# A change to a kernel

A Trainium2 kernel in Tile for eight cores. Each change is traced through the code before it is run; then its result is given, and at the end why.

## The inputs

From the reference program:

~~~python
kernel_name = 'mk_adj_preln_d4_adj_r2_b3a1ae'
~~~

The reference program's inputs, by name, type and shape, before any split over the cores:

~~~text
x: bfloat16 [16, 512, 64]
adj: bfloat16 [16, 512, 512]
L0_gnn_weight: bfloat16 [4, 1, 64, 64]
L0_gnn_bias: bfloat16 [1, 1, 64]
L1_gnn_enc_w: bfloat16 [64, 128]
L1_gnn_enc_b: bfloat16 [128]
L1_gnn_a1_wv: bfloat16 [128, 128]
L1_gnn_a1_bv: bfloat16 [128]
L1_gnn_a1_wk: bfloat16 [128, 128]
L1_gnn_a1_bk: bfloat16 [128]
L1_gnn_a1_wq: bfloat16 [128, 128]
L1_gnn_a1_bq: bfloat16 [128]
L1_gnn_a2_wv: bfloat16 [128, 128]
L1_gnn_a2_bv: bfloat16 [128]
L1_gnn_a2_wk: bfloat16 [128, 128]
L1_gnn_a2_bk: bfloat16 [128]
L1_gnn_a2_wq: bfloat16 [128, 128]
L1_gnn_a2_bq: bfloat16 [128]
L1_gnn_m_w1: bfloat16 [256, 128]
L1_gnn_m_b1: bfloat16 [128]
L1_gnn_m_w2: bfloat16 [128, 128]
L1_gnn_m_b2: bfloat16 [128]
L1_gnn_m_w3: bfloat16 [128, 64]
L1_gnn_m_b3: bfloat16 [64]
L2_gnn_kernel: bfloat16 [64, 64]
~~~

## The kernel

This version passes the check below.

~~~python
from concourse import mybir
F32 = mybir.dt.float32
BF16 = mybir.dt.bfloat16
I32 = mybir.dt.int32
ACT = mybir.ActivationFunctionType
ALU = mybir.AluOpType
AX = mybir.AxisListType
NB = 2
T = 4
C = 64
NEG = 9000000000000000.0
EPS = 1e-05
BIG = 3.0e38
SAFE_LO, SAFE_HI = 1.0e-30, 1.0e30
def input_shard_spec():
    cores = ("core_a", "core_b", "hbm")
    return {"x": (cores, None, None), "adj": (cores, None, None)}
def kernel(tc, ins, outs):
    nc = tc.nc
    import concourse.bass as bass
    from contextlib import ExitStack
    out = outs[0]
    V, A, G, PE = nc.vector, nc.scalar, nc.gpsimd, nc.tensor
    with ExitStack() as ctx:
        const = ctx.enter_context(tc.sbuf_pool(name="const", bufs=1))
        work = ctx.enter_context(tc.sbuf_pool(name="work", bufs=2))
        deep = ctx.enter_context(tc.sbuf_pool(name="deep", bufs=8))
        ps_s = ctx.enter_context(tc.psum_pool(name="ps_s", bufs=4))
        ps_g = ctx.enter_context(tc.psum_pool(name="ps_g", bufs=4))
        def psS():
            return ps_s.tile([128, 512], F32, name="ps")
        def psG():
            return ps_g.tile([128, 512], F32, name="pg")
        x0 = const.tile([128, NB, T, C], BF16, name="x0")
        adj_t = const.tile([128, NB, T, 512], BF16, name="adj")
        adj = [adj_t[:, b] for b in range(NB)]
        h1_t = const.tile([128, NB, 512], BF16, name="h1")
        x1b_t = const.tile([128, NB, T, C], F32, name="x1b")
        x2_t = const.tile([128, NB, T, C], F32, name="x2")
        nc.sync.dma_start(out=x0[:], in_=ins["x"].rearrange("b (p t) c -> p b t c", t=T))
        for b in range(NB):
            src = ins["adj"][b].rearrange("(p t) m -> p t m", t=T)
            nc.sync.dma_start(out=adj[b][:, 0:2, :], in_=src[:, 0:2, :])
            if b == 0:
                w0 = const.tile([C + 1, 4, C], BF16, name="w0")
                nc.sync.dma_start(out=w0[0:C], in_=ins["L0_gnn_weight"].rearrange("k o c d -> c (k o) d"))
            nc.scalar.dma_start(out=adj[b][:, 2:4, :], in_=src[:, 2:4, :])
        dma = nc.sync.dma_start
        head = ExitStack()
        ENG = mybir.EngineType
        head.enter_context(tc.manual_schedule(engines={ENG.PE, ENG.Activation, ENG.DVE, ENG.Pool}))
        ident = const.tile([128, 128], BF16, name="ident")
        V.memset(ident[:], 0.0)
        V.memset(w0[C:C + 1], 0.0)
        dma(out=w0[C:C + 1, 0, :], in_=ins["L0_gnn_bias"][0])
        G.affine_select(
            out=ident[:], in_=ident[:], compare_op=ALU.not_equal, fill=1.0, base=0,
            pattern=[[-1, 128]], channel_multiplier=1,
        )
        ones = const.tile([128, 512], BF16, name="ones")
        V.memset(ones[:], 1.0)
        nhalf = const.tile([128, T], F32, name="nhalf")
        V.memset(nhalf[:], -0.5)
        eps = const.tile([128, 1], F32, name="eps")
        V.memset(eps[:], EPS)
        encw = const.tile([C + 1, 128], BF16, name="encw")
        dma(out=encw[0:C, :], in_=ins["L1_gnn_enc_w"][:, :])
        dma(out=encw[C:C + 1, :], in_=ins["L1_gnn_enc_b"][:].unsqueeze(0))
        def wload(name, src, rows, cols):
            w = const.tile([128, cols], BF16, name=name)
            dma(out=w[0:rows, :], in_=src)
            return w
        att_w = []
        bcol = const.tile([128, 8], BF16, name="bcol")
        bv = const.tile([128, 2, 128], BF16, name="bv")
        V.memset(bv[:], 0.0)
        for i, l in enumerate(("a1", "a2")):
            dma(out=bcol[:, 2 * i:2 * i + 1], in_=ins[f"L1_gnn_{l}_bq"][:].unsqueeze(1))
            dma(out=bcol[:, 2 * i + 1:2 * i + 2], in_=ins[f"L1_gnn_{l}_bk"][:].unsqueeze(1))
            wq = wload(f"wq{l}", ins[f"L1_gnn_{l}_wq"][:, :], 128, 128)
            wk = wload(f"wk{l}", ins[f"L1_gnn_{l}_wk"][:, :], 128, 128)
            wv = wload(f"wv{l}", ins[f"L1_gnn_{l}_wv"][:, :], 128, 128)
            dma(out=bv[0:1, i, :], in_=ins[f"L1_gnn_{l}_bv"][:].unsqueeze(0))
            att_w.append((wq, wk, wv))
        dma(out=bcol[:, 4:5], in_=ins["L1_gnn_m_b1"][:].unsqueeze(1))
        dma(out=bcol[:, 5:6], in_=ins["L1_gnn_m_b2"][:].unsqueeze(1))
        m1 = const.tile([128, 2, 128], BF16, name="m1")
        dma(out=m1[:], in_=ins["L1_gnn_m_w1"].rearrange("(a k) d -> k a d", a=2))
        m2 = wload("m2", ins["L1_gnn_m_w2"][:, :], 128, 128)
        m3 = wload("m3", ins["L1_gnn_m_w3"][:, :], 128, C)
        b3 = const.tile([128, 1, C], BF16, name="b3")
        dma(out=b3[:, 0, :], in_=ins["L1_gnn_m_b3"][:].unsqueeze(0).broadcast_to([128, C]))
        l2w = const.tile([C + 1, C], BF16, name="l2w")
        V.memset(l2w[C:C + 1, :], 0.0)
        dma(out=l2w[0:C, :], in_=ins["L2_gnn_kernel"][:, :])
        warm = const.tile([128, 1], F32, name="warm")
        A.activation(out=warm[:], in_=eps[:], func=ACT.Sqrt)
        def bc(col, n=C):
            return col.unsqueeze(2).broadcast_to([col.shape[0], col.shape[1], n])
        combos = ([(3, -4)], [(2, 2), (3, 12)], [(1, -1), (2, -4), (3, -9)], [(0, 1), (1, 1), (2, 1), (3, 1)])
        mult = {1: ident}
        for f in (-4, 2, 12, -1, -9):
            mult[f] = const.tile([C + 1, C + 1], BF16, name=f"ident_{f}".replace("-", "m"))
            V.tensor_scalar(out=mult[f][:], in0=ident[0:C + 1, 0:C + 1], scalar1=float(f), scalar2=None, op0=ALU.mult)
        v0 = const.tile([C + 1, 4, C], BF16, name="v0")
        bcolf = const.tile([128, 6], F32, name="bcolf")
        def stats(x, n, name):
            st = work.tile([128, n, 6], F32, name=f"st{name}")
            mv = work.tile([128, n, 2], F32, name=f"mv{name}")
            for t in range(n):
                V.bn_stats(out=st[:, t, :], in_=x[t])
            for t in range(n):
                V.bn_aggr(out=mv[:, t, :], in_=st[:, t, :])
            return mv
        def inv_sqrt(src, n, name, bias=0.0):
            o = work.tile([128, n], F32, name=f"sd{name}")
            i = work.tile([128, n], F32, name=f"isd{name}")
            A.activation(out=o[:], in_=src, func=ACT.Sqrt, bias=bias)
            V.reciprocal(i[:], o[:])
            return i
        st = [dict() for _ in range(NB + 1)]
        kept = {}
        def fixed(name, shape, dt):
            if name not in kept:
                kept[name] = const.tile(shape, dt, name=name)
            return kept[name]
        hp0, hp1, hp2 = ([const.tile([128, T, C + 1], BF16, name=f"hp{i}_{b}") for b in range(NB)] for i in range(3))
        for b in range(NB):
            V.memset(hp0[b][:, :, C:C + 1], 1.0)
            V.memset(hp1[b][:, :, C:C + 1], 1.0)
            V.memset(hp2[b][:, :, C:C + 1], 0.0)
        def ln0_stats(b):
            st[b]["st0"] = s0 = work.tile([128, T, 6], F32, name="st0")
            for t in range(T):
                V.bn_stats(out=s0[:, t, :], in_=x0[:, b, t, :])
        def ln0_aggr(b):
            S = st[b]
            S["mv0"] = mv = work.tile([128, T, 2], F32, name="mv0")
            for t in range(T):
                V.bn_aggr(out=mv[:, t, :], in_=S["st0"][:, t, :])
            S["sd0"] = sd = work.tile([128, T], F32, name="sd0")
            A.activation(out=sd[:], in_=mv[:, :, 1], func=ACT.Sqrt, bias=eps[:])
        def ln0_center(b):
            S = st[b]
            S["xc0"] = xc = work.tile([128, T, C], F32, name="xc0")
            V.tensor_tensor(out=xc[:], in0=x0[:, b], in1=bc(S["mv0"][:, :, 0]), op=ALU.subtract)
        def ln0_scale(b):
            S = st[b]
            rstd = work.tile([128, T], F32, name="rstd0")
            V.reciprocal(rstd[:], S["sd0"][:])
            V.scalar_tensor_tensor(out=hp0[b][:, :, 0:C], in0=S["xc0"][:], scalar=0.0, in1=bc(rstd[:]), op0=ALU.max, op1=ALU.mult)
        def gt_half(b, half):
            GT = st[b]["GT"]
            av = adj[b][:].rearrange("p t (q s) -> p t s q", s=T)
            pt = psS()
            ptv = pt[:].bitcast(BF16)
            for mt in range(T):
                for j in range(2):
                    i = 2 * mt + j
                    PE.transpose(ptv[:, i * 128:(i + 1) * 128], av[:, 2 * half + j, mt, :], ident[:])
            pv = ptv.rearrange("p (m q) -> p m q", m=T)
            sl = slice(half * 256, half * 256 + 256)
            V.tensor_copy(out=GT[:, 0:2, sl], in_=pv[:, 0:2])
            A.activation(out=GT[:, 2:4, sl], in_=pv[:, 2:4], func=ACT.Copy)
        def hv_trans(b):
            pt = psG()
            ptv = pt[:].bitcast(BF16)
            for t in range(T):
                PE.transpose(ptv[0:C + 1, t * 128:(t + 1) * 128], hp0[b][:, t, :], ident[:])
            S = st[b]
            S["hT0"] = hT = work.tile([C + 1, T, 128], BF16, name="hT0")
            A.activation(out=hT[:].rearrange("c t q -> c (t q)"), in_=ptv[0:C + 1, 0:512], func=ACT.Copy)
        def hv(b):
            S = st[b]
            S["P"] = []
            for i in range(2):
                p = psG()
                for t in range(T):
                    PE.matmul(p[:, t * 128:(t + 1) * 128], lhsT=S["hT0"][:, t, :],
                              rhs=v0[:, 2 * i:2 * i + 2, :].rearrange("c k d -> c (k d)"), start=True, stop=True)
                S["P"].append(p[:].rearrange("p (t k d) -> p k t d", t=T, k=2))
        def degree(b):
            S = st[b]
            GT = S["GT"]
            pr = psS()
            for mt in range(T):
                for nt in range(T):
                    PE.matmul(pr[:, nt:nt + 1], lhsT=GT[:, mt, nt * 128:(nt + 1) * 128], rhs=ones[:, 0:1],
                              start=(mt == 0 and nt == 0), stop=(mt == T - 1), skip_group_check=True)
            S["rinv"] = rinv = const.tile([128, T], F32, name=f"rinv{b}")
            S["rs"] = rs = const.tile([128, T], F32, name=f"rs{b}")
            S["d"] = d = const.tile([128, T], F32, name=f"d{b}")
            A.activation(out=rs[:], in_=pr[:, 0:T], func=ACT.Sqrt)
            V.reciprocal(rinv[:], pr[:, 0:T])
            S["rg"] = rg = const.tile([128, T], F32, name=f"rg{b}")
            V.tensor_scalar(out=rg[:], in0=pr[:, 0:T], scalar1=1.0, scalar2=None, op0=ALU.add)
            V.reciprocal(d[:], rs[:])
        def guard(b):
            rg = st[b]["rg"]
            np_ = const.tile([128, T], F32, name=f"np{b}")
            V.tensor_scalar(out=np_[:], in0=rg[:], scalar1=0.0, scalar2=BIG, op0=ALU.is_le, op1=ALU.mult)
            V.scalar_tensor_tensor(out=rg[:], in0=np_[:], scalar=BIG, in1=rg[:], op0=ALU.mult, op1=ALU.add)
            st[b]["d2"] = d2 = const.tile([128, T], F32, name=f"d2_{b}")
            G.tensor_tensor(out=d2[:], in0=rg[:], in1=nhalf[:], op=ALU.pow)
        def cheb0(b):
            S = st[b]
            S["w"] = w = work.tile([128, T, C], BF16, name=f"chw{b}")
            S["pk"] = pk = const.tile([128, 2, T, C], BF16, name=f"pk{b}")
            S["xb"] = xb = const.tile([128, T, C], F32, name=f"xb{b}")
            V.tensor_tensor(out=w[:], in0=S["P"][0][:, 0], in1=bc(S["d"][:]), op=ALU.mult)
            V.tensor_tensor(out=pk[:, 0], in0=S["P"][0][:, 1], in1=bc(S["rs"][:]), op=ALU.mult)
            p1 = work.tile([128, 2, T, C], F32, name="p1")
            A.activation(out=p1[:], in_=S["P"][1], func=ACT.Copy)
            G.tensor_tensor(out=pk[:, 1], in0=p1[:, 0], in1=bc(S["rs"][:]), op=ALU.mult)
            G.tensor_tensor(out=xb[:], in0=p1[:, 1], in1=x0[:, b], op=ALU.add)
        def spread(p, GT, rhs, first):
            for mt in range(T):
                for nt in range(T):
                    PE.matmul(p[:, nt * C:(nt + 1) * C], lhsT=GT[:, mt, nt * 128:(nt + 1) * 128], rhs=rhs[:, mt, 0:C],
                              start=(first and mt == 0 and nt == 0), stop=(mt == T - 1), skip_group_check=True)
        def cheb_step(b, k):
            S = st[b]
            p = psS()
            if k > 0:
                PE.matmul(p[:, 0:T * C], lhsT=ident[:], rhs=S["pk"][:, 2 - k].rearrange("p t c -> p (t c)"),
                          start=True, stop=False, skip_group_check=True)
            spread(p, S["GT"], S["w"], k == 0)
            pv = p[:, 0:T * C].rearrange("p (t c) -> p t c", t=T)
            if k > 0:
                w = work.tile([128, T, C], BF16, name=f"chw{b}")
                V.tensor_tensor(out=w[:], in0=pv, in1=bc(S["rinv"][:]), op=ALU.mult)
                S["w"] = w
            else:
                S["x1"] = x1 = const.tile([128, T, C], F32, name=f"x1_{b}")
                for t in range(T):
                    V.scalar_tensor_tensor(
                        out=x1[:, t, :], in0=pv[:, t, :], scalar=S["d"][:, t:t + 1], in1=S["xb"][:, t, :],
                        op0=ALU.mult, op1=ALU.add)
        def norm(b, x, name, with_rg=False):
            mv = stats([x[:, t, :] for t in range(T)], T, name)
            if with_rg:
                ve = work.tile([128, T], F32, name=f"ve{name}")
                V.scalar_tensor_tensor(out=ve[:], in0=mv[:, :, 1], scalar=EPS, in1=st[b]["rg"][:], op0=ALU.add, op1=ALU.mult)
                return mv, inv_sqrt(ve[:], T, name)
            return mv, inv_sqrt(mv[:, :, 1], T, name, eps[:])
        def norm_relu(b, x, name, dst):
            mv, rstd = norm(b, x, name)
            xc = work.tile([128, T, C], F32, name=f"xc{name}")
            V.tensor_tensor(out=xc[:], in0=x[:], in1=bc(mv[:, :, 0]), op=ALU.subtract)
            V.scalar_tensor_tensor(out=dst, in0=xc[:], scalar=0.0, in1=bc(rstd[:]), op0=ALU.max, op1=ALU.mult)
        def transposed(h, name, eng):
            pt = psG()
            ptv = pt[:].bitcast(BF16)
            for t in range(T):
                PE.transpose(ptv[0:C + 1, t * 128:(t + 1) * 128], h[:, t, :], ident[:])
            hT = work.tile([C + 1, 512], BF16, name=name)
            if eng is A:
                A.activation(out=hT[:], in_=ptv[0:C + 1, 0:512], func=ACT.Copy)
            else:
                V.tensor_copy(out=hT[:], in_=ptv[0:C + 1, 0:512])
            return hT
        def ln1a(b):
            S = st[b]
            x1 = S["x1"]
            mv = stats([x1[:, t, :] for t in range(T)], T, f"1{b}")
            if b == 0:
                sd = work.tile([128, T], F32, name="sd1")
                A.activation(out=sd[:], in_=mv[:, :, 1], func=ACT.Sqrt, bias=eps[:])
                A.activation(out=warm[:], in_=sd[:, 0:1], func=ACT.Exp, scale=0.0)
                S["sd1"] = sd
            else:
                ve = work.tile([128, T], F32, name="ve1")
                V.tensor_scalar(out=ve[:], in0=mv[:, :, 1], scalar1=EPS, scalar2=None, op0=ALU.add)
                S["rstd1"] = rstd = work.tile([128, T], F32, name="pw1")
                G.tensor_tensor(out=rstd[:], in0=ve[:], in1=nhalf[:], op=ALU.pow)
            S["xc1"] = xc = work.tile([128, T, C], F32, name=f"xc1{b}")
            V.tensor_tensor(out=xc[:], in0=x1[:], in1=bc(mv[:, :, 0]), op=ALU.subtract)
        def ln1b(b):
            S = st[b]
            if b == 0:
                S["rstd1"] = rstd = work.tile([128, T], F32, name="isd1")
                V.reciprocal(rstd[:], S["sd1"][:])
            V.scalar_tensor_tensor(out=hp1[b][:, :, 0:C], in0=S["xc1"][:], scalar=0.0, in1=bc(S["rstd1"][:]),
                                   op0=ALU.max, op1=ALU.mult)
        def enc_trans(b, eng):
            st[b]["hT1"] = transposed(hp1[b], "hT1", eng)
        def enc(b):
            S = st[b]
            pe = psS()
            PE.matmul(pe[:], lhsT=encw[:], rhs=S["hT1"][:], start=True, stop=True)
            S["h1"] = h1 = h1_t[:, b]
            A.activation(out=h1[:], in_=pe[:], func=ACT.Tanh)
            S["x1b"] = x1b = x1b_t[:, b]
            G.tensor_tensor(out=x1b[:], in0=S["x1"][:], in1=b3[:].broadcast_to([128, T, C]), op=ALU.add)
        def mask_max_a(b):
            st[b]["mx"] = mx = work.tile([128, T, 256], BF16, name="mx")
            V.tensor_tensor(out=mx[:], in0=adj[b][:, :, 0:256], in1=adj[b][:, :, 256:512], op=ALU.max)
            V.tensor_tensor(out=mx[:, :, 0:128], in0=mx[:, :, 0:128], in1=mx[:, :, 128:256], op=ALU.max)
        def mask_max_b(b):
            S = st[b]
            mx = S["mx"]
            V.tensor_tensor(out=mx[:, :, 0:64], in0=mx[:, :, 0:64], in1=mx[:, :, 64:128], op=ALU.max)
            am = work.tile([128, T], BF16, name="am")
            V.tensor_reduce(out=am[:], in_=mx[:, :, 0:64], axis=AX.X, op=ALU.max)
            S["dgm"] = dg = work.tile([128, T, 128], BF16, name="dgm")
            G.tensor_tensor(out=dg[:], in0=ident[:].unsqueeze(1).broadcast_to([128, T, 128]), in1=bc(am[:], 128), op=ALU.mult)
        def mask_spread(b):
            S = st[b]
            p = psS()
            PE.matmul(p[:], lhsT=ones[:, 0:128], rhs=S["dgm"][:].rearrange("p t q -> p (t q)"), start=True, stop=True)
            S["amB"] = amB = work.tile([128, 512], BF16, name="amB")
            A.activation(out=amB[:], in_=p[:], func=ACT.Copy)
            S["keep"] = const.tile([128, T, 512], BF16, name=f"keep{b}")
        def mask_flag(b):
            S = st[b]
            S["flag"] = flag = const.tile([128, 512], BF16, name=f"flag{b}")
            V.tensor_scalar(out=flag[:], in0=S["amB"][:], scalar1=1.0, scalar2=None, op0=ALU.is_equal)
        def mask_keep(b, mts, eng=V):
            S = st[b]
            for mt in mts:
                if eng is V:
                    V.tensor_tensor(out=S["keep"][:, mt, :], in0=S["GT"][:, mt, :], in1=S["amB"][:], op=ALU.is_equal)
                else:
                    df = work.tile([128, 512], BF16, name="df")
                    G.tensor_tensor(out=df[:], in0=S["GT"][:, mt, :], in1=S["amB"][:], op=ALU.subtract)
                    G.tensor_scalar(out=S["keep"][:, mt, :], in0=df[:], scalar1=0.0, scalar2=None, op0=ALU.is_equal)
        def project(b, l, key, h):
            S = st[b]
            w = att_w[l]["qk".index(key)]
            i = 2 * l + "qk".index(key)
            p = psS()
            PE.matmul(p[:], lhsT=w[:], rhs=h[:], start=True, stop=True)
            o = work.tile([128, 512], BF16, name=f"{key}{b}")
            A.activation(out=o[:], in_=p[:], func=ACT.Tanh, bias=bcolf[:, i:i + 1])
            S[key] = o
        def q_flag(b):
            S = st[b]
            qf = work.tile([128, 512], BF16, name=f"qf{b}")
            V.tensor_tensor(out=qf[:], in0=S["q"][:], in1=S["flag"][:], op=ALU.mult)
            S["q"] = qf
        def values(b, l, h):
            S = st[b]
            p = psS()
            PE.matmul(p[:].rearrange("p (t d) -> p t d", t=T), lhsT=ones[:, 0:128],
                      rhs=bv[:, l:l + 1, :].broadcast_to([128, T, 128]), start=True, stop=False, skip_group_check=True)
            for mt in range(T):
                sl = slice(mt * 128, (mt + 1) * 128)
                PE.matmul(p[:, sl], lhsT=h[:, sl], rhs=att_w[l][2][:], start=False, stop=True, skip_group_check=True)
            v = work.tile([128, T, 128], BF16, name=f"v{b}")
            A.activation(out=v[:].rearrange("p t d -> p (t d)"), in_=p[:], func=ACT.Tanh)
            S["v"] = v
        def qkv(b, l, h):
            project(b, l, "q", h)
            project(b, l, "k", h)
            values(b, l, h)
        rin = const.tile([128, 2 * NB, T], F32, name="rin")
        def score(b, mt):
            S = st[b]
            if mt == 0:
                S["e"], S["em"] = [], []
            p = psS()
            PE.matmul(p[:], lhsT=S["k"][:, mt * 128:(mt + 1) * 128], rhs=S["q"][:], start=True, stop=True)
            e = deep.tile([128, 512], BF16, name="e")
            A.activation(out=e[:], in_=p[:], func=ACT.Exp)
            S["e"].append(e)
        def keep_e(b, mt, eng=V):
            S = st[b]
            em = deep.tile([128, 512], BF16, name="em")
            eng.tensor_tensor(out=em[:], in0=S["e"][mt][:], in1=S["keep"][:, mt, :], op=ALU.mult)
            S["em"].append(em)
        def mix(b, mt):
            S = st[b]
            if mt == 0:
                S["pav"] = psG()
            if mt == T - 1:
                S["prs"] = prs = psG()
                for i in range(T):
                    for nt in range(T):
                        PE.matmul(prs[:, nt:nt + 1], lhsT=S["em"][i][:, nt * 128:(nt + 1) * 128], rhs=ones[:, 0:1],
                                  start=(i == 0 and nt == 0), stop=(i == T - 1), skip_group_check=True)
            for nt in range(T):
                sl = slice(nt * 128, (nt + 1) * 128)
                PE.matmul(S["pav"][:, sl], lhsT=S["em"][mt][:, sl], rhs=S["v"][:, mt, :],
                          start=(mt == 0 and nt == 0), stop=(mt == T - 1), skip_group_check=True)
        def scale(b, l):
            S = st[b]
            ri = rin[:, 2 * l + b, :]
            V.reciprocal(ri, S["prs"][:, 0:T])
            S["hr"] = hr = work.tile([128, T, 128], BF16, name="hr")
            V.tensor_tensor(out=hr[:], in0=S["pav"][:].rearrange("p (t d) -> p t d", t=T), in1=bc(ri, 128), op=ALU.mult)
        def turn(b, l):
            S = st[b]
            pt = psG()
            ptv = pt[:].bitcast(BF16)
            for t in range(T):
                PE.transpose(ptv[:, t * 128:(t + 1) * 128], S["hr"][:, t, :], ident[:])
            h = fixed(f"h{2 + l}_{b}", [128, 512], BF16)
            V.tensor_copy(out=h[:], in_=ptv[:, 0:512])
            S[f"h{2 + l}"] = h
        def attend_max(b, l, U):
            S = st[b]
            ph = psG()
            for nt in range(T):
                sl = slice(nt * 128, (nt + 1) * 128)
                p = psS()
                PE.matmul(p[:], lhsT=S["q"][:, sl], rhs=S["k"][:], start=True, stop=True)
                z = work.tile([128, 512], F32, name="z")
                nmx = work.tile([128, 1], F32, name="nmx")
                V.tensor_tensor_reduce(out=z[:], in0=p[:], in1=U[:, nt, :], scale=-1.0, scalar=BIG,
                                       op0=ALU.add, op1=ALU.min, accum_out=nmx[:])
                e = work.tile([128, 512], BF16, name="e")
                rsum = work.tile([128, 1], F32, name="rsum")
                A.activation(out=e[:], in_=z[:], func=ACT.Exp, scale=-1.0, bias=nmx[:], accum_out=rsum[:])
                rinv = work.tile([128, 1], F32, name="rinvs")
                V.reciprocal(rinv[:], rsum[:])
                dg = work.tile([128, 128], BF16, name="dg")
                V.tensor_scalar(out=dg[:], in0=ident[:], scalar1=rinv[:], scalar2=None, op0=ALU.mult)
                pt = psS()
                for mt in range(T):
                    ms = slice(mt * 128, (mt + 1) * 128)
                    PE.matmul(pt[:, ms], lhsT=e[:, ms], rhs=dg[:], start=True, stop=True)
                aT = work.tile([128, 512], BF16, name="aT")
                A.activation(out=aT[:], in_=pt[:], func=ACT.Copy)
                for mt in range(T):
                    PE.matmul(ph[:, sl], lhsT=S["v"][:, mt, :], rhs=aT[:, mt * 128:(mt + 1) * 128],
                              start=(mt == 0), stop=(mt == T - 1))
            h = fixed(f"h{2 + l}_{b}", [128, 512], BF16)
            V.tensor_copy(out=h[:], in_=ph[:])
            S[f"h{2 + l}"] = h
        def blocks(p):
            return p[:, 0:T * C].rearrange("p (t c) -> p t c", t=T)
        def mlp1(b):
            S = st[b]
            p = psS()
            PE.matmul(p[:], lhsT=m1[:, 0, :], rhs=S["h2"][:], start=True, stop=False)
            PE.matmul(p[:], lhsT=m1[:, 1, :], rhs=S["h3"][:], start=False, stop=True)
            S["z1"] = z1 = work.tile([128, 512], BF16, name="z1")
            A.activation(out=z1[:], in_=p[:], func=ACT.Relu, bias=bcolf[:, 4:5])
        def mlp2(b):
            S = st[b]
            p = psS()
            PE.matmul(p[:], lhsT=m2[:], rhs=S["z1"][:], start=True, stop=True)
            S["z2"] = z2 = work.tile([128, 512], BF16, name="z2")
            A.activation(out=z2[:], in_=p[:], func=ACT.Relu, bias=bcolf[:, 5:6])
        def mlp_out(b):
            S = st[b]
            p = psS()
            for t in range(T):
                PE.matmul(p[:, t * C:(t + 1) * C], lhsT=S["z2"][:, t * 128:(t + 1) * 128], rhs=m3[:], start=True, stop=True)
            return p
        def mlp3(b):
            S = st[b]
            p = mlp_out(b)
            S["x2"] = x2 = x2_t[:, b]
            V.tensor_tensor(out=x2[:], in0=blocks(p), in1=S["x1b"][:], op=ALU.add)
        def gcn_norm(b):
            S = st[b]
            x2 = S["x2"]
            mv = stats([x2[:, t, :] for t in range(T)], T, "2")
            ve = work.tile([128, T], F32, name="ve2")
            V.scalar_tensor_tensor(out=ve[:], in0=mv[:, :, 1], scalar=EPS, in1=S["rg"][:], op0=ALU.add, op1=ALU.mult)
            S["rd"] = rd = work.tile([128, T], F32, name="rd")
            G.tensor_tensor(out=rd[:], in0=ve[:], in1=nhalf[:], op=ALU.pow)
            for t in range(T):
                V.tensor_scalar(out=hp2[b][:, t, 0:C], in0=x2[:, t, :], scalar1=mv[:, t, 0:1], scalar2=0.0,
                                op0=ALU.subtract, op1=ALU.max)
        def gcn_trans(b):
            st[b]["hT2"] = transposed(hp2[b], "hT2", A)
        def gcn_weight(b):
            S = st[b]
            p = psS()
            for t in range(T):
                PE.matmul(p[:, t * C:(t + 1) * C], lhsT=S["hT2"][:, t * 128:(t + 1) * 128], rhs=l2w[:], start=True, stop=True)
            S["y"] = y = work.tile([128, T, C], BF16, name="y")
            V.tensor_tensor(out=y[:], in0=blocks(p), in1=bc(S["rd"][:]), op=ALU.mult)
        def gcn_spread(b):
            S = st[b]
            p = psS()
            PE.matmul(p[:, 0:T * C], lhsT=ident[:], rhs=S["y"][:].rearrange("p t c -> p (t c)"), start=True, stop=False,
                      skip_group_check=True)
            spread(p, S["GT"], S["y"], False)
            u = work.tile([128, T, C], F32, name="u")
            V.scalar_tensor_tensor(out=u[:], in0=blocks(p), scalar=0.0, in1=bc(S["d2"][:]), op0=ALU.max, op1=ALU.mult)
            S["x3"] = x3 = work.tile([128, T, C], F32, name="x3")
            V.tensor_tensor(out=x3[:], in0=u[:], in1=S["x2"][:], op=ALU.add)
        res = const.tile([128, NB, T * C], BF16, name="res")
        def agg_norm(b):
            S = st[b]
            x3 = S["x3"]
            mv = stats([x3[:, t, :] for t in range(T)], T, "3")
            S["sd3"] = sd = work.tile([128, T], F32, name="sd3")
            A.activation(out=sd[:], in_=mv[:, :, 1], func=ACT.Sqrt, bias=eps[:])
            S["xc3"] = xc = work.tile([128, T, C], F32, name="xc3")
            V.tensor_tensor(out=xc[:], in0=x3[:], in1=bc(mv[:, :, 0]), op=ALU.subtract)
        def agg_scale(b):
            S = st[b]
            rstd = work.tile([128, T], F32, name="isd3")
            V.reciprocal(rstd[:], S["sd3"][:])
            S["h4"] = h = work.tile([128, T, C], BF16, name="h4")
            V.scalar_tensor_tensor(out=h[:], in0=S["xc3"][:], scalar=0.0, in1=bc(rstd[:]), op0=ALU.max, op1=ALU.mult)
        def agg(b):
            S = st[b]
            p = psS()
            spread(p, S["GT"], S["h4"], True)
            V.scalar_tensor_tensor(
                out=res[:, b, :], in0=p[:, 0:T * C], scalar=0.5, in1=S["x3"][:].rearrange("p t c -> p (t c)"),
                op0=ALU.is_gt, op1=ALU.add)
        every = [const.tile([128, 8, T * C], BF16, name=f"every{b}") for b in range(NB)]
        both = range(NB)
        pw = psG()
        def busy(n):
            for i in range(n):
                PE.matmul(pw[:], lhsT=ones[:, 0:128], rhs=ones[:], start=True, stop=True)
        def weights():
            pv = psG()
            for i, terms in enumerate(combos):
                for j, (k, f) in enumerate(terms):
                    PE.matmul(pv[0:C + 1, i * C:(i + 1) * C], lhsT=mult[f][0:C + 1, 0:C + 1], rhs=w0[:, k, :],
                              start=(j == 0), stop=(j == len(terms) - 1))
            A.activation(out=v0[:].rearrange("c k d -> c (k d)"), in_=pv[0:C + 1, 0:4 * C], func=ACT.Copy)
        for b in both:
            st[b]["GT"] = const.tile([128, T, 512], BF16, name=f"GT{b}")
        busy(5)
        ln0_stats(0)
        ln0_aggr(0)
        ln0_center(0)
        ln0_stats(1)
        gt_half(0, 1)
        ln0_scale(0)
        gt_half(0, 0)
        weights()
        hv_trans(0)
        ln0_aggr(1)
        ln0_center(1)
        degree(0)
        busy(1)
        hv(0)
        cheb0(0)
        ln0_scale(1)
        gt_half(1, 1)
        gt_half(1, 0)
        cheb_step(0, 2)
        mask_max_a(0)
        hv_trans(1)
        cheb_step(0, 1)
        mask_max_b(0)
        degree(1)
        hv(1)
        cheb0(1)
        cheb_step(0, 0)
        mask_spread(0)
        ln1a(0)
        cheb_step(1, 2)
        ln1b(0)
        cheb_step(1, 1)
        enc_trans(0, V)
        mask_flag(0)
        V.tensor_copy(bcolf[:], bcol[:, 0:6])
        mask_keep(0, (0, 1))
        cheb_step(1, 0)
        enc(0)
        qkv(0, 0, st[0]["h1"])
        ln1a(1)
        q_flag(0)
        mask_keep(0, (2, 3))
        score(0, 0)
        score(0, 1)
        ln1b(1)
        enc_trans(1, A)
        keep_e(0, 0)
        mask_max_a(1)
        keep_e(0, 1)
        mask_max_b(1)
        score(0, 2)
        enc(1)
        keep_e(0, 2)
        mask_spread(1)
        score(0, 3)
        project(1, 0, "q", st[1]["h1"])
        mix(0, 0)
        mix(0, 1)
        project(1, 0, "k", st[1]["h1"])
        mask_flag(1)
        keep_e(0, 3)
        q_flag(1)
        mix(0, 2)
        values(1, 0, st[1]["h1"])
        mix(0, 3)
        scale(0, 0)
        mask_keep(1, (0, 1))
        mask_keep(1, (3,), G)
        def attention_pass(b, l, prev, then):
            score(b, 0)
            score(b, 1)
            keep_e(b, 0)
            turn(*prev)
            keep_e(b, 1)
            score(b, 2)
            score(b, 3)
            keep_e(b, 2)
            then[0]()
            mix(b, 0)
            then[1]()
            mix(b, 1)
            then[2]()
            mix(b, 2)
            keep_e(b, 3)
            then[3]()
            mix(b, 3)
            scale(b, l)
        def nothing():
            pass
        def nexts(b, l):
            return (lambda: project(b, l, "q", st[b]["h2"]), lambda: project(b, l, "k", st[b]["h2"]),
                    lambda: values(b, l, st[b]["h2"]), lambda: q_flag(b))
        score(1, 0)
        score(1, 1)
        keep_e(1, 0)
        turn(0, 0)
        keep_e(1, 1)
        mask_keep(1, (2,))
        score(1, 2)
        score(1, 3)
        keep_e(1, 2)
        nx = nexts(0, 1)
        nx[0]()
        mix(1, 0)
        nx[1]()
        mix(1, 1)
        nx[2]()
        mix(1, 2)
        keep_e(1, 3)
        nx[3]()
        mix(1, 3)
        scale(1, 0)
        attention_pass(0, 1, (1, 0), nexts(1, 1))
        guard(0)
        guard(1)
        attention_pass(1, 1, (0, 1), (nothing, nothing, lambda: mlp1(0), nothing))
        mlp2(0)
        mlp3(0)
        turn(1, 1)
        rv = rin[:].rearrange("p a t -> p (a t)")
        nt_ = 2 * NB * T
        cl = const.tile([128, nt_], F32, name="cl")
        ok = const.tile([128, nt_], BF16, name="ok")
        V.tensor_scalar(out=cl[:], in0=rv, scalar1=SAFE_LO, scalar2=SAFE_HI, op0=ALU.max, op1=ALU.min)
        V.tensor_tensor(out=ok[:], in0=cl[:], in1=rv, op=ALU.is_equal)
        mlp1(1)
        pk = psG()
        PE.matmul(pk[:, 0:nt_], lhsT=ones[:, 0:128], rhs=ok[:], start=True, stop=True)
        cnt = const.tile([128, 1], F32, name="cnt")
        V.tensor_reduce(out=cnt[:], in_=pk[:, 0:nt_], axis=AX.X, op=ALU.min)
        safe = const.tile([128, 1], I32, name="safe")
        V.tensor_scalar(out=safe[:], in0=cnt[:], scalar1=127.5, scalar2=None, op0=ALU.is_gt)
        mlp2(1)
        mlp3(1)
        head.close()
        tc.no_sync_barrier()
        safe_v = nc.values_load(safe[0:1, 0:1], min_val=0, max_val=1)
        with tc.If(safe_v == 0):
            with tc.For_i(0, NB, 1) as i:
                one = bass.ds(i, 1)
                b = NB
                U = work.tile([128, T, 512], F32, name="U")
                for t in range(T):
                    V.tensor_scalar(out=U[:, t, :].rearrange("p (s q) -> p s q", s=T),
                                    in0=adj_t[:, one, t, :].rearrange("p b (q s) -> p (b s) q", s=T),
                                    scalar1=1.0, scalar2=NEG, op0=ALU.subtract, op1=ALU.mult)
                hin = work.tile([128, 1, 512], BF16, name="hin")
                V.tensor_copy(out=hin[:], in_=h1_t[:, one, :])
                for l in range(2):
                    qkv(b, l, hin[:, 0] if l == 0 else st[b]["h2"])
                    attend_max(b, l, U)
                mlp1(b)
                mlp2(b)
                V.tensor_tensor(out=x2_t[:, one].rearrange("p b t c -> p (b t) c"), in0=blocks(mlp_out(b)),
                                in1=x1b_t[:, one].rearrange("p b t c -> p (b t) c"), op=ALU.add)
        tc.no_sync_barrier()
        tail = ExitStack()
        tail.enter_context(tc.manual_schedule(engines={ENG.PE, ENG.Activation, ENG.DVE, ENG.Pool}))
        A.activation(out=warm[:], in_=eps[:], func=ACT.Sqrt)
        gcn_norm(0)
        gcn_trans(0)
        gcn_weight(0)
        gcn_norm(1)
        gcn_spread(0)
        gcn_trans(1)
        agg_norm(0)
        gcn_weight(1)
        agg_scale(0)
        gcn_spread(1)
        agg(0)
        agg_norm(1)
        agg_scale(1)
        agg(1)
        tail.close()
        with tc.collective(replica_groups=[list(range(8))], shared_outs=[every[0][:], every[1][:]], sems=2) as cc:
            for b in both:
                cc.remote_dma_broadcast_einops(every[b][:], res[:, b, :], remote_sem=cc.sems[b], repeat="R p f -> S p R f")
            for b in both:
                cc.wait_inc(cc.sems[b], 16, acquire=[every[b][:]])
        for b in both:
            nc.sync.dma_start(
                out=out.rearrange("(r b) (p t) c -> b p r (t c)", b=NB, t=T)[b], in_=every[b][:])
~~~

## The check

Each version is built for the chip and then run in the instruction-level simulator with its race detector on. The run must end, and the outputs must be finite and agree with the reference within bounds. A version can fail by a data race, a semaphore race, a deadlock, NaN or inf, wrong values, a read of memory that it has not written, or a refusal by the build. The simulator fills memory that was never written with NaN and refuses most reads of bytes that still belong to an earlier tile. Tile gives a tile its slot at its first write; tiles of one tag take their slots in the order in which the code first writes them, while other ready work may be reordered; a deadlock over slots is found when the kernel is built. The race detector takes semaphore waits and drains, with what follows from them, as order. Queue order serves between TensorE's matmuls and transposes, except in the row-tile case below; on another engine it does not order a compute instruction's write after an earlier compute instruction's read, whatever the distance. It also counts as data races, when nothing orders them, two engines on one PSUM bank and 32-partition quadrant, reads included; two matmuls from different row tiles of one tiling mode into one bank and quadrant; and two Pool instructions in which different Q7 cores both read or both write the same 16 partitions, the cores being counted from each operand's start partition. A wait on an engine's compute instruction covers its earlier compute instructions. Most reads of SBUF or PSUM bytes last written under another tensor's name are refused, padding included.

## Change 1, to the kernel above

~~~diff
--- before.py
+++ after.py
@@ -26,11 +26,11 @@
         work = ctx.enter_context(tc.sbuf_pool(name="work", bufs=2))
         deep = ctx.enter_context(tc.sbuf_pool(name="deep", bufs=8))
         ps_s = ctx.enter_context(tc.psum_pool(name="ps_s", bufs=4))
-        ps_g = ctx.enter_context(tc.psum_pool(name="ps_g", bufs=4))
+        ps_g = ctx.enter_context(tc.psum_pool(name="ps_g", bufs=2))
         def psS():
             return ps_s.tile([128, 512], F32, name="ps")
         def psG():
-            return ps_g.tile([128, 512], F32, name="pg")
+            return ps_g.tile([128, 2, 512], F32, name="pg")
         x0 = const.tile([128, NB, T, C], BF16, name="x0")
         adj_t = const.tile([128, NB, T, 512], BF16, name="adj")
         adj = [adj_t[:, b] for b in range(NB)]
@@ -51,6 +51,9 @@
         head.enter_context(tc.manual_schedule(engines={ENG.PE, ENG.Activation, ENG.DVE, ENG.Pool}))
         ident = const.tile([128, 128], BF16, name="ident")
         V.memset(ident[:], 0.0)
+        vs = [const.tile([128, T, 129], BF16, name=f"val{b}") for b in range(NB + 1)]
+        for v in vs:
+            G.memset(v[:, :, 128:129], 1.0)
         V.memset(w0[C:C + 1], 0.0)
         dma(out=w0[C:C + 1, 0, :], in_=ins["L0_gnn_bias"][0])
         G.affine_select(
@@ -163,7 +166,7 @@
             V.tensor_copy(out=GT[:, 0:2, sl], in_=pv[:, 0:2])
             A.activation(out=GT[:, 2:4, sl], in_=pv[:, 2:4], func=ACT.Copy)
         def hv_trans(b):
-            pt = psG()
+            pt = psS()
             ptv = pt[:].bitcast(BF16)
             for t in range(T):
                 PE.transpose(ptv[0:C + 1, t * 128:(t + 1) * 128], hp0[b][:, t, :], ident[:])
@@ -173,8 +176,9 @@
         def hv(b):
             S = st[b]
             S["P"] = []
+            pp = psG()
             for i in range(2):
-                p = psG()
+                p = pp[:, i]
                 for t in range(T):
                     PE.matmul(p[:, t * 128:(t + 1) * 128], lhsT=S["hT0"][:, t, :],
                               rhs=v0[:, 2 * i:2 * i + 2, :].rearrange("c k d -> c (k d)"), start=True, stop=True)
@@ -208,11 +212,12 @@
             S["pk"] = pk = const.tile([128, 2, T, C], BF16, name=f"pk{b}")
             S["xb"] = xb = const.tile([128, T, C], F32, name=f"xb{b}")
             V.tensor_tensor(out=w[:], in0=S["P"][0][:, 0], in1=bc(S["d"][:]), op=ALU.mult)
-            V.tensor_tensor(out=pk[:, 0], in0=S["P"][0][:, 1], in1=bc(S["rs"][:]), op=ALU.mult)
-            p1 = work.tile([128, 2, T, C], F32, name="p1")
-            A.activation(out=p1[:], in_=S["P"][1], func=ACT.Copy)
-            G.tensor_tensor(out=pk[:, 1], in0=p1[:, 0], in1=bc(S["rs"][:]), op=ALU.mult)
-            G.tensor_tensor(out=xb[:], in0=p1[:, 1], in1=x0[:, b], op=ALU.add)
+            p1 = work.tile([128, 3, T, C], F32, name="p1")
+            A.activation(out=p1[:, 0], in_=S["P"][0][:, 1], func=ACT.Copy)
+            A.activation(out=p1[:, 1:3], in_=S["P"][1], func=ACT.Copy)
+            G.tensor_tensor(out=pk[:, 0], in0=p1[:, 0], in1=bc(S["rs"][:]), op=ALU.mult)
+            G.tensor_tensor(out=pk[:, 1], in0=p1[:, 1], in1=bc(S["rs"][:]), op=ALU.mult)
+            G.tensor_tensor(out=xb[:], in0=p1[:, 2], in1=x0[:, b], op=ALU.add)
         def spread(p, GT, rhs, first):
             for mt in range(T):
                 for nt in range(T):
@@ -221,10 +226,10 @@
         def cheb_step(b, k):
             S = st[b]
             p = psS()
+            spread(p, S["GT"], S["w"], True)
             if k > 0:
                 PE.matmul(p[:, 0:T * C], lhsT=ident[:], rhs=S["pk"][:, 2 - k].rearrange("p t c -> p (t c)"),
-                          start=True, stop=False, skip_group_check=True)
-            spread(p, S["GT"], S["w"], k == 0)
+                          start=False, stop=True, skip_group_check=True)
             pv = p[:, 0:T * C].rearrange("p (t c) -> p t c", t=T)
             if k > 0:
                 w = work.tile([128, T, C], BF16, name=f"chw{b}")
@@ -249,7 +254,7 @@
             V.tensor_tensor(out=xc[:], in0=x[:], in1=bc(mv[:, :, 0]), op=ALU.subtract)
             V.scalar_tensor_tensor(out=dst, in0=xc[:], scalar=0.0, in1=bc(rstd[:]), op0=ALU.max, op1=ALU.mult)
         def transposed(h, name, eng):
-            pt = psG()
+            pt = psS()
             ptv = pt[:].bitcast(BF16)
             for t in range(T):
                 PE.transpose(ptv[0:C + 1, t * 128:(t + 1) * 128], h[:, t, :], ident[:])
@@ -346,9 +351,8 @@
             for mt in range(T):
                 sl = slice(mt * 128, (mt + 1) * 128)
                 PE.matmul(p[:, sl], lhsT=h[:, sl], rhs=att_w[l][2][:], start=False, stop=True, skip_group_check=True)
-            v = work.tile([128, T, 128], BF16, name=f"v{b}")
-            A.activation(out=v[:].rearrange("p t d -> p (t d)"), in_=p[:], func=ACT.Tanh)
-            S["v"] = v
+            S["v"] = v = vs[b]
+            A.activation(out=v[:, :, 0:128], in_=p[:].rearrange("p (t d) -> p t d", t=T), func=ACT.Tanh)
         def qkv(b, l, h):
             project(b, l, "q", h)
             project(b, l, "k", h)
@@ -372,25 +376,21 @@
             S = st[b]
             if mt == 0:
                 S["pav"] = psG()
-            if mt == T - 1:
-                S["prs"] = prs = psG()
-                for i in range(T):
-                    for nt in range(T):
-                        PE.matmul(prs[:, nt:nt + 1], lhsT=S["em"][i][:, nt * 128:(nt + 1) * 128], rhs=ones[:, 0:1],
-                                  start=(i == 0 and nt == 0), stop=(i == T - 1), skip_group_check=True)
             for nt in range(T):
-                sl = slice(nt * 128, (nt + 1) * 128)
-                PE.matmul(S["pav"][:, sl], lhsT=S["em"][mt][:, sl], rhs=S["v"][:, mt, :],
-                          start=(mt == 0 and nt == 0), stop=(mt == T - 1), skip_group_check=True)
+                PE.matmul(S["pav"][:, nt // 2, (nt % 2) * 129:(nt % 2 + 1) * 129], lhsT=S["em"][mt][:, nt * 128:(nt + 1) * 128],
+                          rhs=S["v"][:, mt, :], start=(mt == 0 and nt % 2 == 0), stop=(mt == T - 1), skip_group_check=True)
         def scale(b, l):
             S = st[b]
             ri = rin[:, 2 * l + b, :]
-            V.reciprocal(ri, S["prs"][:, 0:T])
+            pv = S["pav"][:, :, 0:258].rearrange("p a (t d) -> p a t d", t=2)
+            ri2 = ri.rearrange("p (a t) -> p a t", a=2)
+            V.reciprocal(ri2, pv[:, :, :, 128])
             S["hr"] = hr = work.tile([128, T, 128], BF16, name="hr")
-            V.tensor_tensor(out=hr[:], in0=S["pav"][:].rearrange("p (t d) -> p t d", t=T), in1=bc(ri, 128), op=ALU.mult)
+            V.tensor_tensor(out=hr[:].rearrange("p (a t) d -> p a t d", a=2), in0=pv[:, :, :, 0:128],
+                            in1=ri2.unsqueeze(3).broadcast_to([128, 2, 2, 128]), op=ALU.mult)
         def turn(b, l):
             S = st[b]
-            pt = psG()
+            pt = psS()
             ptv = pt[:].bitcast(BF16)
             for t in range(T):
                 PE.transpose(ptv[:, t * 128:(t + 1) * 128], S["hr"][:, t, :], ident[:])
@@ -399,7 +399,7 @@
             S[f"h{2 + l}"] = h
         def attend_max(b, l, U):
             S = st[b]
-            ph = psG()
+            ph = psG()[:, 0]
             for nt in range(T):
                 sl = slice(nt * 128, (nt + 1) * 128)
                 p = psS()
@@ -422,7 +422,7 @@
                 aT = work.tile([128, 512], BF16, name="aT")
                 A.activation(out=aT[:], in_=pt[:], func=ACT.Copy)
                 for mt in range(T):
-                    PE.matmul(ph[:, sl], lhsT=S["v"][:, mt, :], rhs=aT[:, mt * 128:(mt + 1) * 128],
+                    PE.matmul(ph[:, sl], lhsT=S["v"][:, mt, 0:128], rhs=aT[:, mt * 128:(mt + 1) * 128],
                               start=(mt == 0), stop=(mt == T - 1))
             h = fixed(f"h{2 + l}_{b}", [128, 512], BF16)
             V.tensor_copy(out=h[:], in_=ph[:])
@@ -434,7 +434,7 @@
             p = psS()
             PE.matmul(p[:], lhsT=m1[:, 0, :], rhs=S["h2"][:], start=True, stop=False)
             PE.matmul(p[:], lhsT=m1[:, 1, :], rhs=S["h3"][:], start=False, stop=True)
-            S["z1"] = z1 = work.tile([128, 512], BF16, name="z1")
+            S["z1"] = z1 = fixed("z1_0" if b == 0 else "z1_1", [128, 512], BF16)
             A.activation(out=z1[:], in_=p[:], func=ACT.Relu, bias=bcolf[:, 4:5])
         def mlp2(b):
             S = st[b]
@@ -459,7 +459,7 @@
             mv = stats([x2[:, t, :] for t in range(T)], T, "2")
             ve = work.tile([128, T], F32, name="ve2")
             V.scalar_tensor_tensor(out=ve[:], in0=mv[:, :, 1], scalar=EPS, in1=S["rg"][:], op0=ALU.add, op1=ALU.mult)
-            S["rd"] = rd = work.tile([128, T], F32, name="rd")
+            S["rd"] = rd = fixed(f"rd{b}", [128, T], F32)
             G.tensor_tensor(out=rd[:], in0=ve[:], in1=nhalf[:], op=ALU.pow)
             for t in range(T):
                 V.tensor_scalar(out=hp2[b][:, t, 0:C], in0=x2[:, t, :], scalar1=mv[:, t, 0:1], scalar2=0.0,
@@ -507,12 +507,12 @@
                 op0=ALU.is_gt, op1=ALU.add)
         every = [const.tile([128, 8, T * C], BF16, name=f"every{b}") for b in range(NB)]
         both = range(NB)
-        pw = psG()
         def busy(n):
+            pw = psS()
             for i in range(n):
                 PE.matmul(pw[:], lhsT=ones[:, 0:128], rhs=ones[:], start=True, stop=True)
         def weights():
-            pv = psG()
+            pv = psS()
             for i, terms in enumerate(combos):
                 for j, (k, f) in enumerate(terms):
                     PE.matmul(pv[0:C + 1, i * C:(i + 1) * C], lhsT=mult[f][0:C + 1, 0:C + 1], rhs=w0[:, k, :],
@@ -543,45 +543,48 @@
         mask_max_a(0)
         hv_trans(1)
         cheb_step(0, 1)
-        mask_max_b(0)
         degree(1)
         hv(1)
         cheb0(1)
         cheb_step(0, 0)
-        mask_spread(0)
         ln1a(0)
         cheb_step(1, 2)
+        mask_max_b(0)
         ln1b(0)
+        enc_trans(0, V)
         cheb_step(1, 1)
-        enc_trans(0, V)
+        mask_spread(0)
+        busy(1)
+        enc(0)
+        V.tensor_copy(bcolf[:], bcol[:, 0:6])
+        mask_max_a(1)
+        cheb_step(1, 0)
         mask_flag(0)
-        V.tensor_copy(bcolf[:], bcol[:, 0:6])
-        mask_keep(0, (0, 1))
-        cheb_step(1, 0)
-        enc(0)
+        mask_keep(0, (0,))
         qkv(0, 0, st[0]["h1"])
         ln1a(1)
         q_flag(0)
-        mask_keep(0, (2, 3))
+        mask_keep(0, (1,))
         score(0, 0)
         score(0, 1)
         ln1b(1)
+        mask_keep(0, (2,))
         enc_trans(1, A)
         keep_e(0, 0)
-        mask_max_a(1)
+        mask_max_b(1)
+        mask_keep(0, (3,))
         keep_e(0, 1)
-        mask_max_b(1)
         score(0, 2)
         enc(1)
         keep_e(0, 2)
-        mask_spread(1)
         score(0, 3)
         project(1, 0, "q", st[1]["h1"])
         mix(0, 0)
+        mask_spread(1)
         mix(0, 1)
         project(1, 0, "k", st[1]["h1"])
+        keep_e(0, 3)
         mask_flag(1)
-        keep_e(0, 3)
         q_flag(1)
         mix(0, 2)
         values(1, 0, st[1]["h1"])
@@ -593,10 +596,10 @@
             score(b, 0)
             score(b, 1)
             keep_e(b, 0)
+            score(b, 2)
+            score(b, 3)
             turn(*prev)
             keep_e(b, 1)
-            score(b, 2)
-            score(b, 3)
             keep_e(b, 2)
             then[0]()
             mix(b, 0)
@@ -616,11 +619,11 @@
         score(1, 0)
         score(1, 1)
         keep_e(1, 0)
+        score(1, 2)
+        score(1, 3)
         turn(0, 0)
         keep_e(1, 1)
         mask_keep(1, (2,))
-        score(1, 2)
-        score(1, 3)
         keep_e(1, 2)
         nx = nexts(0, 1)
         nx[0]()
@@ -636,7 +639,8 @@
         attention_pass(0, 1, (1, 0), nexts(1, 1))
         guard(0)
         guard(1)
-        attention_pass(1, 1, (0, 1), (nothing, nothing, lambda: mlp1(0), nothing))
+        attention_pass(1, 1, (0, 1), (nothing,) * 4)
+        mlp1(0)
         mlp2(0)
         mlp3(0)
         turn(1, 1)
@@ -647,14 +651,13 @@
         V.tensor_scalar(out=cl[:], in0=rv, scalar1=SAFE_LO, scalar2=SAFE_HI, op0=ALU.max, op1=ALU.min)
         V.tensor_tensor(out=ok[:], in0=cl[:], in1=rv, op=ALU.is_equal)
         mlp1(1)
-        pk = psG()
+        gcn_norm(0)
+        pk = psS()
         PE.matmul(pk[:, 0:nt_], lhsT=ones[:, 0:128], rhs=ok[:], start=True, stop=True)
         cnt = const.tile([128, 1], F32, name="cnt")
         V.tensor_reduce(out=cnt[:], in_=pk[:, 0:nt_], axis=AX.X, op=ALU.min)
         safe = const.tile([128, 1], I32, name="safe")
         V.tensor_scalar(out=safe[:], in0=cnt[:], scalar1=127.5, scalar2=None, op0=ALU.is_gt)
-        mlp2(1)
-        mlp3(1)
         head.close()
         tc.no_sync_barrier()
         safe_v = nc.values_load(safe[0:1, 0:1], min_val=0, max_val=1)
@@ -676,25 +679,24 @@
                 mlp2(b)
                 V.tensor_tensor(out=x2_t[:, one].rearrange("p b t c -> p (b t) c"), in0=blocks(mlp_out(b)),
                                 in1=x1b_t[:, one].rearrange("p b t c -> p (b t) c"), op=ALU.add)
+            gcn_norm(0)
         tc.no_sync_barrier()
-        tail = ExitStack()
-        tail.enter_context(tc.manual_schedule(engines={ENG.PE, ENG.Activation, ENG.DVE, ENG.Pool}))
-        A.activation(out=warm[:], in_=eps[:], func=ACT.Sqrt)
-        gcn_norm(0)
+        mlp2(1)
+        A.activation(out=warm[:], in_=st[1]["z2"][:, 0:1], func=ACT.Sqrt)
         gcn_trans(0)
         gcn_weight(0)
+        mlp3(1)
+        gcn_spread(0)
         gcn_norm(1)
-        gcn_spread(0)
         gcn_trans(1)
         agg_norm(0)
         gcn_weight(1)
         agg_scale(0)
+        agg(0)
         gcn_spread(1)
-        agg(0)
         agg_norm(1)
         agg_scale(1)
         agg(1)
-        tail.close()
         with tc.collective(replica_groups=[list(range(8))], shared_outs=[every[0][:], every[1][:]], sems=2) as cc:
             for b in both:
                 cc.remote_dma_broadcast_einops(every[b][:], res[:, b, :], remote_sem=cc.sems[b], repeat="R p f -> S p R f")
~~~

### Trace

1. Hunks in order.
 - `ps_g` becomes 2 slots of `[128, 2, 512]` F32.
 - `vs`: three const tiles `[128, T, 129]`, column 128 set by Pool.
 - `hv_trans`, `transposed`, `turn`, `busy`, `weights` and `pk` move to `psS`.
 - `hv` uses two halves of one `psG` tile.
 - `cheb0`: `p1` grows to 3 planes, and `pk[:, 0]` moves from V to Pool.
 - `cheb_step`: the identity matmul comes last.
 - `values` writes `vs[b]`; `mix` accumulates 129 columns per block; `scale` reads the sums from column 128.
 - `attend_max` takes half 0 of a `psG` tile and `0:128` of `v`.
 - `z1` and `rd` become fixed const tiles.
 - Mask, score and turn calls are reordered. `gcn_norm(0)` is issued before the If and again inside it. `mlp2(1)` and `mlp3(1)` go after the If. The tail loses `manual_schedule`.

2. PSUM space. One `psG` tile is 2*512*4 = 4096 bytes, two banks; two slots take 4 banks. `ps_s` takes 4. The total is 8 of 8, which fits exactly.

3. SBUF space. Added: `val` 3*1032 B, `p1` 2*1024 B, `z1` 2*1024 B, plus two small `rd` tiles. Removed: work tags `v0`, `v1`, `v2` at 2*1024 B each, `z1` at 2*1024 B, and the work `rd`. The net change is downward.

4. `vs`. Does anything read column 128 unwritten? `G.memset(v[:, :, 128:129], 1.0)` covers all T blocks of all three tiles before any `mix`. `A.activation(out=v[:, :, 0:128], ...)` writes the rest, `[128,4,128]` from `[128,4,128]`. Losing the double buffer matters only if `values(b,1)` overtakes `mix(b,*)` of layer 0. `nx[2]()` writes `vs[0]` after `mix(0, 3)` in code, and `values(1,1)` in `attention_pass(0, 1, ...)` comes after the first `mix(1, 3)`. ACT write against PE read is a cross-engine dependency on one tile, so Tile emits the wait.

5. `hv` and `cheb0`. `pp[:, 0]` and `pp[:, 1]` are separate banks, and each matmul writes 128 columns. V reads `P[0][:, 0]` and A reads `P[0][:, 1]` in the same bank. Is that a collision? The Trainium skill's PSUM page says reads by two engines of one bank and quadrant collide. Both reads are of one tile, and Tile serializes same-bank accesses from two engines within a tensor. The matching of planes: `p1[:, 0]` is the old `P[0][:, 1]`, and `p1[:, 1:3]` is `P[1]`; Pool uses 0 for `pk[:,0]`, 1 for `pk[:,1]`, 2 for `xb`. Pool never touches PSUM, and every Pool operand starts at partition 0, so each core stays on its own partitions.

6. `cheb_step`. With `first=True`, (mt 0, nt 0) has `start=True`, which clears the bank's bits on all four quadrants. nt 1 to 3 then find clear bits and overwrite; mt 1 to 3 add. The identity matmul with `start=False` covers 256 columns whose bits are all set, so it adds `pk`. The sum is unchanged.

7. `mix`. nt 0 goes to bank 0 columns 0:129, nt 1 to bank 0 129:258, nt 2 and 3 likewise in bank 1. `start` at mt 0 falls on nt 0 and nt 2, the first write into each bank. nt 1 and 3 overwrite on clear bits. At mt 3 `stop` is set, with no data effect. Moving operand 129 columns, below 512, and each output stays in one bank. Closed by `start=(mt == 0 and nt % 2 == 0)`.

8. `scale`. 258 = 2*129, so `pv` is `[128,2,2,129]` and `pv[:, :, :, 128]` is `[128,2,2]`, matching `ri2`. Index order (a,t) gives nt = 2a+t. The multiply has `[2,2,128]` free dims: three, which the 3-D pattern of `tensor_tensor` holds; one input is in PSUM, one in SBUF. A read across two banks is allowed on trn2.

9. Slot order of `ps`. Could a write wait for a tile whose reader comes later in code? Every `psS` tile is written and last read inside one call (`mlp_out`'s is read right after return); `busy` tiles have no reader. The same holds for `pg`: `pp` ends in `cheb0`, and `pav` ends in `scale` before the next `mix(.,0)`. Code order is therefore a valid order for all slots.

10. Work and deep tags after reordering. `amB`, `mx`, `dgm`, `hT1`: one per batch, two slots. `hr`: (0,0), (1,0); the third is written in `scale(0,1)`, after `turn(0,0)`. `e` and `em`: four per pass, eight slots; each batch finishes its four `keep_e` and `mix` before eight more are made. No cycle.

11. Reordered producers, batch 0.
 - `mask_max_b(0)` precedes `mask_spread(0)`, which creates `keep`; `mask_flag(0)` precedes `q_flag(0)`.
 - `mask_keep` pieces 0, 1, 2, 3 each precede their `keep_e`.
 - `bcolf` is copied before `qkv(0, ...)`; `enc(0)` does not use it.
 - Batch 1: `mask_max_b(1)`, `mask_spread(1)`, `mask_flag(1)`, `q_flag(1)` are in order, and `mask_keep(1, (2,))` precedes `keep_e(1, 2)`.
 - `turn(0,0)` precedes `nx[0]()`, and the lambdas look up `h2` late. `turn(0,1)` precedes `mlp1(0)`; `turn(1,1)` precedes `mlp1(1)`.

12. Fallback and late `mlp2(1)`. Would `mlp3(1)` overwrite the safe `x2_t[:, 1]` with fast-path data? In the loop b = 2, so `fixed("z1_0" if b == 0 else "z1_1", ...)` gives `z1_1`. The last trip, i = 1, leaves batch 1's safe `z1` there, and `st[1]["z1"]` is the same tile. `mlp2(1)` thus recomputes the safe result. When the branch is skipped, `z1_1` holds `mlp1(1)`'s value. `gcn_norm(0)` inside the If, after the loop, refreshes `hp2[0]` and `rd0`, the same const tiles that the later calls read; `rg` was finished by `guard(0)`. Both paths agree.

13. Unmanaged tail. Is the start flag in `agg` at risk from reordering? There (0,0) alone starts, and nt 1 to 3 name other columns. All 16 matmuls need the same `h4`, made by one V instruction; Tile keeps same-bank TensorE pairs in queue order. `gcn_spread` starts with an identity matmul overlapping all later ones. The slot argument of step 9 holds for ready-order scheduling too, since first writes follow code order per tag.

14. Remaining lines. `A.activation(out=warm[:], in_=st[1]["z2"][:, 0:1], func=ACT.Sqrt)` reads Relu output, non-negative and written. `z2` goes batch 0, fallback, batch 1; each is read before its slot returns. The sends read `res[:, b, :]`, written by `agg(b)`. How the collective's waits are placed among tail work is not printed; each wait acquires `every[b]`, which this core's own send names first, so no printed line makes a cycle.

15. Weighing. No fault is found. The riskiest access is `mlp2(1)` reading `z1_1` after a conditional rewrite, closed by the shared name in `fixed`. Next comes the shared bank in `cheb0`, closed by Tile's bank tracking. The residual doubt is the unpinned schedule of the tail. The forecast is a pass.

Verdict before the run: it passes the check (chance of passing: 86 in 100).

### Result

The version passed the check.

## Why change 1 passed

A near version deadlocked:

~~~text
concourse.bass_interp.DeadlockException: Deadlock detected!
Tile v0_191 (needed by I-272, InstActivation from kernel.py::520) is waiting for a slot of tag 'v0' (without tag= or offset=, a tile's tag is its name) of pool 'const' (bufs=1); all of that tag's slots are held by v0_125.
If the tiles on a line above must be live at the same time, raise bufs= for their tag or give some of them another tag.
Core 0, ins I-279, InstActivation from kernel.py::175 deadlocked waiting for instruction I-272, InstActivation from kernel.py::520 to start in instruction I-279
[cut]
~~~

From that version to this one:

~~~diff
--- before.py
+++ after.py
@@ -52,5 +52,5 @@
         ident = const.tile([128, 128], BF16, name="ident")
         V.memset(ident[:], 0.0)
-        vs = [const.tile([128, T, 129], BF16, name=f"v{b}") for b in range(NB + 1)]
+        vs = [const.tile([128, T, 129], BF16, name=f"val{b}") for b in range(NB + 1)]
         for v in vs:
             G.memset(v[:, :, 128:129], 1.0)
~~~

Values tiles now live in pool `const`, `bufs=1`, beside the combined weights `v0 = const.tile([C + 1, 4, C], BF16, name="v0")`. By the Tile rule that the message repeats, a tile's tag is its name unless one is given, and tiles of one tag share its slots. So `name=f"val{b}"` gives `val0` to `val2`, and no other `const` tile has those names.

The near version's only differing line says `name=f"v{b}"`, so `vs[0]` is also `v0`. The message says `v0_191`, needed by I-272, waits for the one slot that `v0_125` holds. Counted from the hunk headers of the change, line 520 is the activation in `weights()`, so I-272 is that activation and `v0_191` is the weights tile. The other tile of the tag, `v0_125`, is then `vs[0]`, first written by `G.memset(v[:, :, 128:129], 1.0)`. `vs[0]` gives its slot back only after its last reads, in `mix` of batch 0's second layer (the fallback uses `vs[2]`); those depend on `hv`, which reads the weights. That is a cycle. I-279, at line 175 the activation in `hv_trans`, waits for I-272 to start.

Before the change the values tile `v0` stood in pool `work`, so the equal name did no harm. Whether the passing version runs on a chip: not run.

The trace in hindsight. The forecast was right, but by reasons that omit the nearest danger: no step compares the new `const` names with `name="v0"`. Step 3 lists work tags "`v0`, `v1`, `v2`" without asking about the other pool.

Step 9 is false in "Every `psS` tile is written and last read inside one call": `pk = psS()` stands at the top level, written by a matmul there and read by `V.tensor_reduce`. Its read still precedes later `psS` tiles, so the conclusion holds.

Step 14 left the placing of the collective's waits open: as called here, `cc.wait_inc` only declares a coming count and itself holds no engine, and this core's later accesses to `every[b]`, the output DMAs, wait for it. The open doubt of step 15 about the unpinned tail is settled for the simulator alone.

To carry over. When a change moves a tile into a pool with `bufs=1`, compare its tag (without `tag=` or `offset=`, its name) with the tag of every other tile in that pool, generated names expanded, since tiles of one tag share its slots and, with one slot, two tiles needed at the same time then deadlock.
